# A change to a kernel

A Trainium2 kernel in raw Bass. Each change is traced through the code before it is run; then its result is given, and at the end why.

## The inputs

From the reference program:

~~~python
kernel_name = 'mk_gnn_resnorm_d1_gnn_r8_f1b6d4'
~~~

The reference program's inputs, by name, type and shape:

~~~text
x: float32 [6250, 128]
src: int32 [200000]
dst: int32 [200000]
L0_gnn_Wq: float32 [2, 128, 128]
L0_gnn_bq: float32 [2, 128]
L0_gnn_Wk: float32 [2, 128, 128]
L0_gnn_bk: float32 [2, 128]
L0_gnn_Wv: float32 [2, 128, 128]
L0_gnn_bv: float32 [2, 128]
L0_gnn_Wo: float32 [2, 128, 128]
L0_gnn_bo: float32 [2, 128]
L0_gnn_Wpos: float32 [2, 128, 128]
L0_gnn_bpos: float32 [2, 128]
L0_gnn_Wdeg: float32 [2, 1, 128]
L0_gnn_bdeg: float32 [2, 128]
L0_gnn_ln1_g: float32 [2, 128]
L0_gnn_ln1_b: float32 [2, 128]
L0_gnn_ln2_g: float32 [2, 128]
L0_gnn_ln2_b: float32 [2, 128]
L0_gnn_W1: float32 [2, 128, 512]
L0_gnn_b1: float32 [2, 512]
L0_gnn_W2: float32 [2, 512, 128]
L0_gnn_b2: float32 [2, 128]
~~~

## The kernel

This version passes the check below. Parts that the changes do not touch are left out, as marked.

~~~python
from contextlib import ExitStack
import concourse.bass as bass
from concourse import mybir
ALU = mybir.AluOpType
ACT = mybir.ActivationFunctionType
AX_X = mybir.AxisListType.X
F32 = mybir.dt.float32
I32 = mybir.dt.int32
BF16 = mybir.dt.bfloat16
U8 = mybir.dt.uint8
P = 128
N, D, H, L, FF, E = 6250, 128, 8, 2, 512, 200000
HD = D // H
NT = -(-N // P)
NP = NT * P
LAST = N - (NT - 1) * P
T = 8
CH = T * P
NC = -(-E // CH)
EP = NC * CH
HALF = P // 2
NW = (N - 1) // HALF + 1
QROWS = (NW - 1) * HALF + P
MW = D + H
FC = FF // P
QKV = 3 * D
FAR = 1 << 14
OUTSIDE = 255
LIMIT = 50.0
EPS = 1e-5
RING_KV = 4
WORK = 5
LAG = 2
CPT = -(-P * E // (N * CH))
HG = 28
HEAD_START = 6
OUT_TILES = 6
NEWTON = 3
RSQRT_MAGIC = float(0x5F3759DF)
class Counter:
    def __init__(self, sem):
        self.sem, self.value = sem, 0
class Lane:
    def __init__(self, done):
        self.done, self.queue, self.seen = done, [], {}
        self.before, self.regular, self.general = self.queue, [], []
    def done_point(self):
        return self.done, self.done.value
    def wait(self, *points):
        for counter, value in points:
            if self.seen.get(counter, 0) < value:
                self.seen[counter] = value
                self.queue.append(lambda e, s=counter.sem, v=value: e.wait_ge(s, v))
    def do(self, instruction, *args, after=(), **kw):
        self.wait(*after)
        self.done.value += 1
        self.queue.append(lambda e: instruction(*args, **kw).then_inc(self.done.sem, 1))
        return self.done, self.done.value
    def part(self, last, instruction, *args, after=(), **kw):
        if last:
            return self.do(instruction, *args, after=after, **kw)
        self.wait(*after)
        self.queue.append(lambda e: instruction(*args, **kw))
    def dma(self, counter, start, *args, after=(), **kw):
        self.wait(*after)
        counter.value += 16
        self.queue.append(lambda e: start(*args, **kw).then_inc(counter.sem, 16))
        return counter, counter.value
    def play(self, engine, irregular):
        for step in self.before:
            step(engine)
        is_irregular = engine.value_load(irregular, min_val=0, max_val=2 * NC)
        with engine.If(is_irregular == 0):
            for step in self.regular:
                step(engine)
        with engine.Else():
            for step in self.general:
                step(engine)
class Ring:
    def __init__(self, buffers):
        self.buffers, self.free, self.turn = buffers, [()] * len(buffers), 0
    def take(self):
        i = self.turn % len(self.buffers)
        self.turn += 1
        free, self.free[i] = self.free[i], None
        assert free is not None, "the buffer is still held"
        return i, self.buffers[i], free
def graph_transformer(nc, x, src, dst, Wq, bq, Wk, bk, Wv, bv, Wo, bo, Wpos, bpos, Wdeg, bdeg,
                      ln1_g, ln1_b, ln2_g, ln2_b, W1, b1, W2, b2, out):
    with ExitStack() as ctx:
        def sb(name, shape, dt=F32):
            return ctx.enter_context(nc.sbuf_tensor(name, shape, dt))
        def counter(name):
            return Counter(ctx.enter_context(nc.semaphore(name)))
        kv_table = [nc.dram_tensor(f"kv_table{l}", [NP, 2 * D], F32).ap() for l in range(L)]
        q_table = [nc.dram_tensor(f"q_table{l}", [QROWS, D], F32).ap() for l in range(L)]
        rel_table = nc.dram_tensor("rel_table", [EP], U8).ap()
        win_table = nc.dram_tensor("win_table", [NW, 2], I32).ap()
        x_all = sb("x_all", [P, NT, D])
# ... lines 100 to 109 left out
        work = sb("work", [P, WORK, 5 * P + QKV + MW + 32])
# ... lines 111 to 143 left out
        def carve(size):
            nonlocal n_bufs
            n_bufs += size
            return scratch[:, n_bufs - size:n_bufs]
# ... lines 148 to 151 left out
        accf = acc[:].rearrange("p w m -> p (w m)")
        in_acc = NW * MW // QKV
        def qkv_early(lo, hi):
            mem, first = (accf, 0) if lo < in_acc else (scratch, in_acc)
            return mem[:, (lo - first) * QKV:(hi - first) * QKV].rearrange("p (j n) -> p j n", n=QKV)
        spare = scratch[:, (NT - in_acc) * QKV:]
        src_lo = spare[:, 0:NC * T // 2].bitcast(BF16)
        stat = spare[:, NC * T // 2:NC * T // 2 + 14 * NT]
        deg_w = stat[:, 0:6 * NT]
        hist = kv_ring[:].rearrange("p a b c -> p (a b c)").bitcast(BF16)
# ... lines 162 to 165 left out
        iota_rep = hist[:, 2 * (n_lo + n_hi):3 * n_lo + 2 * n_hi].rearrange("p (v g) -> p v g", g=HG)
        src_hi = hist[:, 3 * n_lo + 2 * n_hi:3 * n_lo + 2 * n_hi + NC * T]
        src_digits = [hist[:, i * n_lo:i * n_lo + 2 * NC * T].bitcast(I32) for i in range(2)]
        by_chunk = sb("by_chunk", [1, 8, NC])
        first_i, last_i, base_i = (by_chunk[:, i, :].bitcast(I32) for i in range(3))
        base = by_chunk[:, 3, :]
        one_row = by_chunk[:, 4:8, :]
        psum = ctx.enter_context(nc.psum_tensor("psum", [P, 8, 512], F32))
        q_edge_ring = Ring([psum[:, 2 * i:2 * i + 2, :].rearrange("p b n -> p (b n)") for i in range(2)])
        sum_ring = Ring([psum[:, 4, 0:MW]])
        node_ring = Ring([psum[:, 5 + i, :] for i in range(3)])
        early_ring = Ring([psum[:, i, :] for i in range(5)])
        sp, pe, act, dve, pool = (Lane(counter(n)) for n in ("sp_done", "pe_done", "act_done", "dve_done", "pool_done"))
        c_const = counter("weights_in")
        c_x = counter("x_in")
        c_src, c_src_any = counter("src_in"), counter("src_in_any_order")
        c_dst, c_bounds = counter("dst_in"), counter("bounds_in")
        c_rel_out = counter("rel_out")
        c_qkv_out = [counter(f"qkv_out{i}") for i in range(WORK)]
        c_q_out, c_kv_out = counter("q_out"), counter("kv_out")
        c_zero = counter("zero_rows_out")
        c_win = counter("win_table_out")
        g_in, g_rows = counter("general_in"), counter("general_gathered")
        g_dve, g_pe, g_act = (counter(f"general_{n}") for n in ("dve", "pe", "act"))
        c_kv = [counter(f"gathered{i}") for i in range(RING_KV)]
        c_rel = [counter(f"rel_in{i}") for i in range(2)]
        c_qwin = [counter(f"q_win_in{i}") for i in range(2)]
        c_self = [counter(f"self_in{i}") for i in range(WORK)]
        c_xin = [counter(f"x_again{i}") for i in range(WORK)]
        c_out = [counter(f"out{i}") for i in range(WORK)]
        x_full = x[0:(NT - 1) * P, :].rearrange("(j p) f -> p j f", p=P)
        pad_x = dve.do(nc.vector.memset, x_all[:, NT - 1, :], 0.0)
        src_any_in = sp.dma(c_src_any, nc.sync.dma_start, src_idx[:], src.rearrange("(p k) -> p k", p=P))
        sp.dma(c_x, nc.sync.dma_start, x_all[:, 0:NT - 1, :], x_full)
        x_in = sp.dma(c_x, nc.sync.dma_start, x_all[0:LAST, NT - 1, :], x[(NT - 1) * P:N, :], after=[pad_x])
        def const(to, what):
            sp.dma(c_const, nc.sync.dma_start, to, what, allow_slow_non_contiguous=True)
        for l in range(L):
            for i, (W, b) in enumerate(((Wq, bq), (Wk, bk), (Wv, bv))):
                const(w_qkv[:, l, i * D:(i + 1) * D], W[l])
                const(b_qkv[:, l, i * D:(i + 1) * D], b[l].partition_broadcast(P))
# ... lines 207 to 209 left out
            const(w_2[:, l, :, :], W2[l].rearrange("(c p) n -> p c n", p=P))
            for i, v in enumerate((bpos, bdeg, ln1_g, ln1_b, ln2_g, ln2_b)):
                const(cols[:, l, i:i + 1], v[l].rearrange("(p a) -> p a", a=1))
            const(cols[:, l, 7:8], Wdeg[l, 0].rearrange("(p a) -> p a", a=1))
# ... lines 214 to 218 left out
        chunks = dst.rearrange("(a c n) -> a c n", a=1, n=CH)
# ... lines 220 to 242 left out
        win_out = act.dma(c_win, nc.scalar.dma_start, win_table.rearrange("(a w) b -> a w b", a=1), win_rows[:], after=[a, b])
        def ws(slot):
            w = work[:, slot, :]
            f = {"row": w[:, 0:P], "col": w[:, P:2 * P], "g": w[:, 2 * P:2 * P + 4 * P], "qkv": w[:, 5 * P:5 * P + QKV]}
            o = 5 * P + QKV
            return f, w[:, o:o + MW], w[:, o + MW:o + MW + 32]
# ... lines 249 to 276 left out
        def rsqrt(v, y, t, after):
            a = dve.do(nc.vector.tensor_scalar, t.bitcast(I32), v.bitcast(I32), 1, None, ALU.logical_shift_right, after=after)
            a = dve.do(nc.vector.tensor_scalar, y.bitcast(I32), t.bitcast(I32), -1.0, RSQRT_MAGIC, ALU.mult, ALU.add, after=[a])
            for _ in range(NEWTON):
                if v.shape[1] == 1:
                    a = dve.do(nc.vector.tensor_scalar, t, y, y, v, ALU.mult, ALU.mult, after=[a])
                else:
                    a = dve.do(nc.vector.tensor_tensor, t, y, y, ALU.mult, after=[a])
                    a = dve.do(nc.vector.tensor_tensor, t, t, v, ALU.mult, after=[a])
                a = dve.do(nc.vector.tensor_scalar, t, t, -0.5, 1.5, ALU.mult, ALU.add, after=[a])
                a = dve.do(nc.vector.tensor_tensor, y, y, t, ALU.mult, after=[a])
            return a
# ... lines 289 to 338 left out
        def transposed(xhat, ring, hT, after, g_col, b_col):
            i, ps, free = ring.take()
            a = pe.do(nc.tensor.transpose, ps[:, 0:P], xhat, ident[:], after=[*after, shapes_in, *free])
            yield
            a = act.do(nc.scalar.activation, hT, ps[:, 0:P], ACT.Identity, scale=g_col, bias=b_col, after=[a, weights_in])
            ring.free[i] = [a]
            yield a
        work_free = [[wz_in]] + [[] for _ in range(WORK - 1)]
        work_turn = [0]
        def take_work():
            s = work_turn[0] % WORK
            work_turn[0] += 1
            return s, work_free[s]
        def early(j):
# ... lines 353 to 367 left out
            a = pe.do(nc.tensor.matmul, ps[:, 0:QKV], f["row"], w_qkv[:, 0, :], start=True, stop=True, after=[a, *free])
# ... lines 369 to 373 left out
            qkv_early_in[j] = pool.do(nc.gpsimd.tensor_tensor, row, row, b_qkv[:, 0, :], ALU.add, after=[a])
        def pipeline(generators, width, between=None):
            waiting, active = list(generators), []
            while waiting or active:
                if waiting and len(active) < width:
                    active.append(waiting.pop(0))
                active = [g for g in active if next(g, True) is not True]
                if between is not None:
                    next(between, None)
        chunk_points = []
        def beside():
            for n, _ in enumerate(h_steps):
                if n == n_steps // 3:
                    chunk_points.extend(chunk_windows())
                yield
                yield
        pipeline([early(j) for j in range(NT)], WORK - 1, beside())
        windows_in, steps_in, plan_in, rel_in, rel_out, src_in = chunk_points
        for _ in h_steps:
            pass
        hist_done = (pe.done, pe.done.value)
        dw = [deg_w[:, i * NT:(i + 1) * NT] for i in range(5)]
        valid, deg, dev, sq, one = dw[0], dw[1], dw[2], dw[3], dw[4]
        a = pool.do(nc.gpsimd.affine_select, out=valid, in_=ones[:, 0:NT], pattern=[[-P, NT]], compare_op=ALU.is_ge,
                                              fill=0.0, base=N - 1, channel_multiplier=-1, after=[shapes_in, part_in])
        b = dve.do(nc.vector.scalar_tensor_tensor, out=deg, in0=counts, scalar=1.0, in1=valid, op0=ALU.add, op1=ALU.mult, after=[a, hist_done, part_in])
        a = dve.do(nc.vector.tensor_reduce, one[:, 0:1], deg, AX_X, ALU.add, after=[b])
        total = psum[:, 7, 0:1]
        a = pe.do(nc.tensor.matmul, total, ones[:], one[:, 0:1], start=True, stop=True, after=[a])
        a = dve.do(nc.vector.tensor_scalar, one[:, 1:2], total, -1.0 / N, None, ALU.mult, after=[a])
        a = dve.do(nc.vector.scalar_tensor_tensor, out=dev, in0=deg, scalar=one[:, 1:2], in1=valid, op0=ALU.add, op1=ALU.mult, after=[a])
        a = dve.do(nc.vector.tensor_tensor, sq, dev, dev, ALU.mult, after=[a])
        a = dve.do(nc.vector.tensor_reduce, one[:, 2:3], sq, AX_X, ALU.add, after=[a])
        a = pe.do(nc.tensor.matmul, total, ones[:], one[:, 2:3], start=True, stop=True, after=[a])
        a = dve.do(nc.vector.tensor_scalar, one[:, 3:4], total, 1.0 / (N - 1), None, ALU.mult, after=[a])
        a = rsqrt(one[:, 3:4], one[:, 4:5], one[:, 5:6], [a])
        a = dve.do(nc.vector.tensor_scalar, one[:, 6:7], one[:, 4:5], one[:, 3:4], 1e-6, ALU.mult, ALU.add, after=[a])
        a = dve.do(nc.vector.reciprocal, one[:, 7:8], one[:, 6:7], after=[a])
        a = dve.do(nc.vector.tensor_scalar, deg_z[:], dev, one[:, 7:8], None, ALU.mult, after=[a])
        a = pe.do(nc.tensor.transpose, psum[0:NT, 7, 0:P], deg_z[:], ident[:], after=[a])
        deg_in = dve.do(nc.vector.tensor_copy, deg_zT[:], psum[0:NT, 7, 0:P], after=[a])
        node_ring.free = [[deg_in]] * 3
        def qkv_tile(l, j, s, xpT, after, ring):
            f, _, _ = ws(s)
            i, ps, free = ring.take()
            a = pe.do(nc.tensor.matmul, ps[:, 0:QKV], xpT, w_qkv[:, l, :], start=True, stop=True, after=[*after, *free])
            yield
            a = dve.do(nc.vector.tensor_tensor, f["qkv"], ps[:, 0:QKV], b_qkv[:, l, :], ALU.add, after=[a])
            ring.free[i] = [a]
            rows_ = slice(j * P, (j + 1) * P)
            c = c_qkv_out[s]
            sp.dma(c, nc.sync.dma_start, q_table[l][rows_, :], f["qkv"][:, 0:D], after=[a])
            a = sp.dma(c, nc.sync.dma_start, kv_table[l][rows_, :], f["qkv"][:, D:QKV])
            work_free[s] = [a]
            tables_out[l].append(a)
        tables_out = [[], []]
        ends = [*range(0, in_acc, OUT_TILES), *range(in_acc, NT, OUT_TILES), NT]
        for lo, hi in zip(ends, ends[1:]):
            for j in range(lo, hi):
                row = qkv_early(j, j + 1)[:, 0, :]
                last = dve.do(nc.vector.scalar_tensor_tensor, out=row, in0=wz[:], scalar=deg_z[:, j:j + 1], in1=row,
                              op0=ALU.mult, op1=ALU.add, after=[deg_in, wz_in, qkv_early_in[j]])
            group, nodes = qkv_early(lo, hi), slice(lo * P, hi * P)
            q = act.dma(c_q_out, nc.scalar.dma_start, q_table[0][nodes, :].rearrange("(j p) n -> p j n", p=P), group[:, :, 0:D], after=[last])
            kv = sp.dma(c_kv_out, nc.sync.dma_start, kv_table[0][nodes, :].rearrange("(j p) n -> p j n", p=P), group[:, :, D:QKV], after=[last])
        tables_out[0] += [q, kv]
        before_edges = [q, kv, last, rel_out, hist_done, plan_in, act.done_point()]
        acc_zero = dve.do(nc.vector.memset, accf, 0.0, after=before_edges)
        lanes = (sp, pe, act, dve, pool)
        for lane in lanes:
            lane.wait(plan_in, steps_in)
        early_free = [p for r in early_ring.free for p in r]
        scratch_free = before_edges
        counters = [v for v in (*[lane.done for lane in lanes], *c_qkv_out, *c_kv, *c_rel, *c_qwin, *c_self, *c_xin, *c_out)]
        snapshot = ([v.value for v in counters], [dict(lane.seen) for lane in lanes], [list(w) for w in work_free],
                    [list(f) for f in node_ring.free], work_turn[0])
        kv_free, rel_free, qwin_free, att_free = [], [], [], []
        prod_free, ok_free, acc_cleared = [], [], []
        acc_in, state = {}, {}
        def begin(queues):
            values, seen, free, node_free, turn = snapshot
            for v, value in zip(counters, values):
                v.value = value
            for lane, s_, queue in zip(lanes, seen, queues):
                lane.seen, lane.queue = dict(s_), queue
            for b in range(WORK):
                work_free[b] = list(free[b])
            work_turn[0] = turn
            node_ring.free = [list(f) for f in node_free]
            for r in (q_edge_ring, sum_ring, onehot_ring, onehotT_ring, msg_ring):
                r.free, r.turn = [early_free + scratch_free] * len(r.buffers), 0
            kv_free[:] = [[hist_done]] * RING_KV
            rel_free[:], qwin_free[:], att_free[:] = [[], []], [[], []], [[], []]
            prod_free[:], ok_free[:], acc_cleared[:] = scratch_free, [], []
            acc_in["last"] = acc_zero
            del tables_out[1][:]
            state.clear()
        def load_rel(c):
            b = c % 2
            r = sp.dma(c_rel[b], nc.sync.dma_start, rel_b[:, b, :], rel_table[c * CH:(c + 1) * CH].partition_broadcast(P),
                       after=[rel_out, *rel_free[b]])
            state[c] = {"rel": r}
        def load_queries(l, c):
            b = c % 2
            def q_load():
                w = nc.sync.value_load(window[0:1, c:c + 1], min_val=0, max_val=NW - 1)
                return nc.sync.dma_start(q_win[:, b, :], q_table[l][bass.ds(w * HALF, P), :])
            state[c]["q"] = sp.dma(c_qwin[b], q_load, after=[windows_in, zeros_out, *tables_out[l], *qwin_free[b]])
        def gather(l, c):
            k = c % RING_KV
            pool.wait(src_in, *tables_out[l], *kv_free[k])
            for t in range(T):
                g = pool.dma(c_kv[k], nc.gpsimd.indirect_dma_start, kv_ring[:, k, t, :], None, kv_table[l],
                    bass.IndirectOffsetOnAxis(ap=src_idx[:, c * T + t:c * T + t + 1], axis=0))
            state.setdefault(("g", c), g)
            state[("g", c)] = g
        def exp_and_ln():
            act.queue.append(lambda e: e.preload_act_table_set("natural_log_exp_and_others"))
        def onehot(c):
            i, s_, free = onehot_ring.take()
            a = dve.do(nc.vector.tensor_tensor, s_, rel[:, c, :].unsqueeze(2).to_broadcast([P, T, P]), iota[:].unsqueeze(1).to_broadcast([P, T, P]),
                ALU.is_equal, after=[rel_in, iota_in, *free])
            state[c].update(S=s_, S_i=i, S_in=a)
        def onehotT(c):
            st = state[c]
            i, sT, free = onehotT_ring.take()
            a = act.do(nc.scalar.activation, sT, rel_b[:, c % 2, :], ACT.Abs, bias=neg_part[:], after=[st["rel"], neg_part_in, *free])
            rel_free[c % 2] = [a]
            a = act.do(nc.scalar.activation, sT, sT, ACT.Relu, bias=1.0, scale=-1.0, after=[a])
            st.update(ST=sT.rearrange("p (m t) -> p m t", t=T), ST_i=i, ST_in=a)
        def spread(c):
            st = state[c]
            i, ps, free = q_edge_ring.take()
            pe.wait(st["ST_in"], st["q"], *free)
            for t in range(T):
                a = pe.part(t == T - 1, nc.tensor.matmul, ps[:, t * P:(t + 1) * P], st["ST"][:, :, t], q_win[:, c % 2, :],
                            start=True, stop=True)
            onehotT_ring.free[st["ST_i"]] = [a]
            qwin_free[c % 2] = [a]
            st.update(qe=ps, qe_i=i, qe_in=a)
        def products(c):
            st = state[c]
            k = c % RING_KV
            a = dve.do(nc.vector.tensor_tensor, prod.rearrange("p (t d) -> p t d", t=T), st["qe"].rearrange("p (t d) -> p t d", t=T),
                                                 kv_ring[:, k, :, 0:D], ALU.mult,
                       after=[st["qe_in"], state[("g", c)], *prod_free])
            q_edge_ring.free[st["qe_i"]] = [a]
            st.update(prod_in=a)
        def scores(c):
            st = state[c]
            b = c % 2
            a = dve.do(nc.vector.tensor_reduce, att[:, b, :, :].rearrange("p t h -> p (t h)"),
                                                 prod.rearrange("p (g d) -> p g d", d=HD), AX_X, ALU.add,
                       after=[st["prod_in"], *att_free[b]])
            prod_free[:] = [a]
            d = dve.do(nc.vector.tensor_tensor, att_ok[:], att[:, b], att[:, b], ALU.is_equal, after=[a, *ok_free])
            a = dve.do(nc.vector.tensor_scalar, att_clip[:], att[:, b], -LIMIT, LIMIT, ALU.max, ALU.min, after=[a, *ok_free])
            a = dve.do(nc.vector.tensor_tensor, att[:, b], att_clip[:], att_ok[:], ALU.mult, after=[a, d])
            ok_free[:] = [a]
            st.update(att_in=a)
        def weights_of(c):
            st = state[c]
            b = c % 2
            mi, m_, free = msg_ring.take()
            a = act.do(nc.scalar.activation, m_[:, :, D:MW], att[:, b], ACT.Exp, after=[st["att_in"], *free])
            att_free[b] = [a]
            st.update(m=m_, m_i=mi, ex_in=a)
        def messages(c):
            st = state[c]
            m_ = st["m"]
            k = c % RING_KV
            a = dve.do(nc.vector.tensor_tensor, m_[:, :, 0:D].rearrange("p t (h d) -> p t h d", d=HD),
                kv_ring[:, k, :, D:2 * D].rearrange("p t (h d) -> p t h d", d=HD),
                m_[:, :, D:MW].unsqueeze(3).to_broadcast([P, T, H, HD]), ALU.mult, after=[st["ex_in"]])
            kv_free[k] = [a]
            i, ps, free = sum_ring.take()
            pe.wait(a, st["S_in"], *free)
            for t in range(T):
                b = pe.part(t == T - 1, nc.tensor.matmul, ps, st["S"][:, t, :], m_[:, t, :], start=t == 0, stop=t == T - 1)
            onehot_ring.free[st["S_i"]] = [b]
            msg_ring.free[st["m_i"]] = [b]
            st.update(sum=ps, sum_i=i, sum_in=b)
        def accumulate(c):
            st = state.pop(c)
            def add():
                w = nc.vector.value_load(window[0:1, c:c + 1], min_val=0, max_val=NW - 1)
                row = acc[:, bass.ds(w, 1), :].rearrange("p a m -> p (a m)")
                return nc.vector.tensor_tensor(row, row, st["sum"], ALU.add)
            a = dve.do(add, after=[st["sum_in"], acc_in["last"], *acc_cleared])
            acc_in["last"] = a
            sum_ring.free[st["sum_i"]] = [a]
        def statistics(j, tiny, after):
            a = dve.do(nc.vector.bn_stats, tiny[:, 0:6], x_all[:, j, :], after=after)
            return dve.do(nc.vector.bn_aggr, tiny[:, 6:8], tiny[:, 0:6], after=[a])
        def normalised(j, tiny, to, a):
            mean, v, y, t = (tiny[:, i:i + 1] for i in (6, 8, 9, 10))
            a = act.do(nc.scalar.activation, v, tiny[:, 7:8], ACT.Identity, bias=small[:, 0:1], after=[a, small_in])
            a = act.do(nc.scalar.activation, t, v, ACT.Ln, after=[a])
            a = act.do(nc.scalar.activation, y, t, ACT.Exp, scale=-0.5, after=[a])
            a = act.do(nc.scalar.activation, t, y, ACT.Square, after=[a])
            a = act.do(nc.scalar.activation, t, t, ACT.Copy, scale=v, after=[a])
            a = act.do(nc.scalar.activation, t, t, ACT.Identity, scale=-0.5, bias=small[:, 1:2], after=[a])
            a = act.do(nc.scalar.activation, y, y, ACT.Copy, scale=t, after=[a])
            yield
            a = dve.do(nc.vector.tensor_scalar, to, x_all[:, j, :], mean, y, ALU.subtract, ALU.mult, after=[a])
            yield a
        def node_tile(l, j):
            s, free = take_work()
            f, own, tiny = ws(s)
            rows_ = slice(j * P, (j + 1) * P)
            sp.dma(c_self[s], nc.sync.dma_start, f["qkv"][:, 0:D], q_table[l][rows_, :], after=[*tables_out[l], *free])
            a = sp.dma(c_self[s], nc.sync.dma_start, f["qkv"][:, D:QKV], kv_table[l][rows_, :])
            yield
            yield
            sa, sok = tiny[:, 16:16 + H], tiny[:, 24:24 + H]
            a = dve.do(nc.vector.tensor_tensor, f["row"], f["qkv"][:, 0:D], f["qkv"][:, D:2 * D], ALU.mult, after=[a])
            a = dve.do(nc.vector.tensor_reduce, sa, f["row"].rearrange("p (h d) -> p h d", d=HD), AX_X, ALU.add, after=[a])
            b = dve.do(nc.vector.tensor_tensor, sok, sa, sa, ALU.is_equal, after=[a])
            a = dve.do(nc.vector.tensor_scalar, sa, sa, -LIMIT, LIMIT, ALU.max, ALU.min, after=[a, b])
            a = dve.do(nc.vector.tensor_tensor, sa, sa, sok, ALU.mult, after=[a, b])
            a = act.do(nc.scalar.activation, own[:, D:MW], sa, ACT.Exp, after=[a])
            yield
            a = dve.do(nc.vector.tensor_tensor, own[:, 0:D].rearrange("p (h d) -> p h d", d=HD),
                                                 f["qkv"][:, 2 * D:QKV].rearrange("p (h d) -> p h d", d=HD),
                                                 own[:, D:MW].unsqueeze(2).to_broadcast([P, H, HD]), ALU.mult, after=[a])
            yield
            i, ps, free = node_ring.take()
            parts = [(ident, acc[:, 2 * j, :])]
            if j > 0:
                parts.append((down, acc[:, 2 * j - 1, :]))
            if 2 * j + 1 < NW:
                parts.append((up, acc[:, 2 * j + 1, :]))
            pe.wait(a, acc_in["last"], *free)
            pe.part(False, nc.tensor.matmul, ps[:, 0:MW], ident[:], own, start=True, stop=False)
            for n, (m_, what) in enumerate(parts):
                a = pe.part(n == len(parts) - 1, nc.tensor.matmul, ps[:, 0:MW], m_[:], what, start=False,
                            stop=n == len(parts) - 1)
            yield
            if l + 1 < L:
                done = slice(max(2 * j - 1, 0), 2 * j + 1 if j < NT - 1 else NW)
                b = act.do(nc.scalar.memzero, acc[:, done, :], after=[a])
                acc_cleared[:] = [b]
            den = tiny[:, 0:H]
            b = dve.do(nc.vector.tensor_scalar, den, ps[:, D:MW], 1e-16, None, ALU.mult, after=[a])
            b = dve.do(nc.vector.tensor_tensor, den, den, ps[:, D:MW], ALU.add, after=[b])
            b = dve.do(nc.vector.reciprocal, den, den, after=[b])
            a = dve.do(nc.vector.tensor_tensor, f["row"].rearrange("p (h d) -> p h d", d=HD),
                                                 ps[:, 0:D].rearrange("p (h d) -> p h d", d=HD),
                                                 den.unsqueeze(2).to_broadcast([P, H, HD]), ALU.mult, after=[b])
            node_ring.free[i] = [a]
            yield
            i, ps, free = node_ring.take()
            a = pe.do(nc.tensor.transpose, ps[:, 0:P], f["row"], ident[:], after=[a, *free])
            yield
            a = act.do(nc.scalar.copy, f["col"], ps[:, 0:P], after=[a])
# ... lines 629 to 641 left out
            i, ps, free = node_ring.take()
            pe.wait(a, *free)
            for n in range(FC):
                a = pe.part(n == FC - 1, nc.tensor.matmul, ps[:, n * P:(n + 1) * P], w_1[:, l, n * P:(n + 1) * P], f["col"],
# ... lines 646 to 658 left out
            yield
            a = dve.do(nc.vector.tensor_tensor, x_all[:, j, :], x_all[:, j, :], ps[:, 0:D], ALU.add, after=[a])
            node_ring.free[i] = [a]
            if l + 1 < L:
                b = statistics(j, tiny, [a])
                for a in normalised(j, tiny, f["row"], b):
                    yield
                for a in transposed(f["row"], node_ring, f["col"], [a], cols[:, l + 1, 2:3], cols[:, l + 1, 3:4]):
                    yield
                b = act.do(nc.scalar.activation, f["g"][0:NT, 0:D], w_deg[:], ACT.Copy, scale=ident[0:NT, j:j + 1], after=[a])
                yield
                i, ps, free = node_ring.take()
                pe.part(False, nc.tensor.matmul, ps[:, 0:P], w_pos[:, l + 1, :], f["col"], start=True, stop=False, after=[a, *free])
                pe.part(False, nc.tensor.matmul, ps[:, 0:P], ident[:], f["col"], start=False, stop=False)
                a = pe.do(nc.tensor.matmul, ps[:, 0:P], f["g"][0:NT, 0:D], deg_zT[:], start=False, stop=True, after=[b])
                yield
                a = act.do(nc.scalar.activation, f["row"], ps[:, 0:P], ACT.Identity, bias=cols[:, l + 1, 6:7], after=[a])
                node_ring.free[i] = [a]
                yield
                yield from qkv_tile(l + 1, j, s, f["row"], [a], node_ring)
            else:
                n = P if j < NT - 1 else LAST
                b = sp.dma(c_xin[s], nc.sync.dma_start, f["row"][0:n, :], x[j * P:j * P + n, :], after=[a])
                yield
                yield
                a = dve.do(nc.vector.tensor_tensor, x_all[0:n, j, :], x_all[0:n, j, :], f["row"][0:n, :], ALU.add, after=[a, b])
                b = statistics(j, tiny, [a])
                for a in normalised(j, tiny, f["col"], b):
                    yield
                a = sp.dma(c_out[s], nc.sync.dma_start, out[j * P:j * P + n, :], f["col"][0:n, :], after=[a])
                work_free[s] = [a]
        def outputs_written():
            sp.wait(*[(c, c.value) for c in (*c_out, *c_qkv_out)], rel_out, zeros_out, win_out)
        DVE_OPS = 11
        def general_edges(l):
            any_S, any_ST, any_dst_b = onehot_ring.buffers[0], onehotT_ring.buffers[0], onehot_ring.buffers[1]
            any_dst_b = any_dst_b.rearrange("p t j -> p (t j)").bitcast(I32)
            any_msg, any_q, any_sum = msg_ring.buffers[0], q_edge_ring.buffers[0], sum_ring.buffers[0]
            rows_in = kv_ring[:, 0, :, :]
            q0, score = q_win[:, 0, :], att[:, 0]
            N_IN = 5
            def load_steps(e):
                n = general_n[e]
                window_number = e.alloc_register(f"window_number{l}")
                with e.Fori(0, NC) as c:
                    chunk = e.snap(c)
                    w0 = e.value_load(window[0:1, bass.ds(chunk, 1)], min_val=0, max_val=NW - 1)
                    count = e.value_load(passes[0:1, bass.ds(chunk, 1)], min_val=1, max_val=NT)
                    e.reg_mov(window_number, w0)
                    with e.Fori(0, count):
                        e.wait_ge(g_dve.sem, e.snap(n) * DVE_OPS + 1)
                        w = e.snap(window_number, min_val=0, max_val=NW - 1)
                        edges = bass.ds(chunk * CH, CH)
                        for to, what in ((any_idx[:], src[edges].rearrange("(p t) -> p t", p=P)),
                                         (any_dst[:], dst[edges].rearrange("(p t) -> p t", p=P)),
                                         (any_dst_b, dst[edges].partition_broadcast(P)),
                                         (any_win[:], win_table[bass.ds(w, 1), :].rearrange("a b -> (a b)").partition_broadcast(P)),
                                         (q0, q_table[l][bass.ds(w * HALF, P), :])):
                            e.dma_start(to, what).then_inc(g_in.sem, 16)
                        e.reg_add(window_number, window_number, 2)
                        e.reg_add(n, n, 1)
            def over_steps(e, body):
                n = general_n[e]
                total = e.value_load(steps[0:1, 0:1], min_val=NC, max_val=NC + NW)
                with e.Fori(0, total):
                    body(e, e.snap(n))
            def gather_step(e, n):
                e.wait_ge(g_in.sem, n * (16 * N_IN) + 16 * N_IN)
                e.reg_add(general_n[e], general_n[e], 1)
                for t in range(T):
                    e.indirect_dma_start(rows_in[:, t, :], None, kv_table[l],
                                         bass.IndirectOffsetOnAxis(ap=any_idx[:, t:t + 1], axis=0)).then_inc(g_rows.sem, 16)
            def product_step(e, n):
                e.wait_ge(g_dve.sem, n * DVE_OPS + 5)
                e.wait_ge(g_in.sem, n * (16 * N_IN) + 16 * N_IN)
                ST = any_ST.rearrange("p (m t) -> p m t", t=T)
                for t in range(T):
                    last = e.matmul(any_q[:, t * P:(t + 1) * P], ST[:, :, t], q0, start=True, stop=True)
                last.then_inc(g_pe.sem, 1)
                e.wait_ge(g_dve.sem, n * DVE_OPS + 11)
                for t in range(T):
                    last = e.matmul(any_sum, any_S[:, t, :], any_msg[:, t, :], start=t == 0, stop=t == T - 1)
                last.then_inc(g_pe.sem, 1)
                e.reg_add(general_n[e], general_n[e], 1)
            def exp_step(e, n):
                e.wait_ge(g_dve.sem, n * DVE_OPS + 10)
                e.activation(any_msg[:, :, D:MW], score, ACT.Exp).then_inc(g_act.sem, 1)
                e.reg_add(general_n[e], general_n[e], 1)
            def vector_step(e, n):
                done = [1]
                def op(instruction, *args):
                    instruction(*args).then_inc(g_dve.sem, 1)
                    done[0] += 1
                    e.wait_ge(g_dve.sem, n * DVE_OPS + done[0])
                e.wait_ge(g_in.sem, n * (16 * N_IN) + 16 * N_IN)
                op(e.tensor_copy, any_base[:], any_win[:, 0:1])
                op(e.tensor_scalar, any_rel[:], any_dst[:], any_base[:], None, ALU.subtract)
                op(e.tensor_tensor, any_S, any_rel[:].unsqueeze(2).to_broadcast([P, T, P]),
                   iota[:].unsqueeze(1).to_broadcast([P, T, P]), ALU.is_equal)
# ... lines 758 to 760 left out
                op(e.tensor_tensor, prod.rearrange("p (t d) -> p t d", t=T), any_q.rearrange("p (t d) -> p t d", t=T),
                   rows_in[:, :, 0:D], ALU.mult)
                op(e.tensor_reduce, score.rearrange("p t h -> p (t h)"), prod.rearrange("p (g d) -> p g d", d=HD), AX_X, ALU.add)
                op(e.tensor_tensor, att_ok[:], score, score, ALU.is_equal)
                op(e.tensor_scalar, score, score, -LIMIT, LIMIT, ALU.max, ALU.min)
                op(e.tensor_tensor, score, score, att_ok[:], ALU.mult)
                e.wait_ge(g_act.sem, n + 1)
                op(e.tensor_tensor, any_msg[:, :, 0:D].rearrange("p t (h d) -> p t h d", d=HD),
                   rows_in[:, :, D:2 * D].rearrange("p t (h d) -> p t h d", d=HD),
                   any_msg[:, :, D:MW].unsqueeze(3).to_broadcast([P, T, H, HD]), ALU.mult)
                e.wait_ge(g_pe.sem, n * 2 + 2)
                e.reg_add(general_n[e], general_n[e], 1)
                w = e.value_load(any_win[0:1, 1:2], min_val=0, max_val=NW - 1)
                row = acc[:, bass.ds(w, 1), :].rearrange("p a m -> p (a m)")
                op(e.tensor_tensor, row, row, any_sum, ALU.add)
            start = [windows_in, steps_in, win_out, zeros_out, acc_zero, *tables_out[l], *acc_cleared, *early_free,
                     *[lane.done_point() for lane in (pe, act, dve)]]
            for lane, body in ((sp, load_steps), (pool, gather_step), (pe, product_step), (act, exp_step), (dve, vector_step)):
                lane.wait(*start)
                if l == 0:
                    lane.queue.append(general_begin)
                if lane is sp:
                    lane.queue.append(load_steps)
                else:
                    lane.queue.append(lambda e, body=body: over_steps(e, body))
            acc_in["last"] = dve.do(nc.vector.memset, any_base[:], 0.0)
        general_n = {}
        def general_begin(e):
            general_n[e] = e.alloc_register("general_step")
            e.reg_mov(general_n[e], 0)
        begin([lane.general for lane in lanes])
        dve.queue.append(lambda e: e.memset(any_base[:], 0.0).then_inc(g_dve.sem, 1))
        for l in range(L):
            exp_and_ln()
            general_edges(l)
            pipeline([node_tile(l, j) for j in range(NT)], WORK - 1)
        outputs_written()
        begin([lane.regular for lane in lanes])
        for l in range(L):
            active, waiting = [], [node_tile(l, j) for j in range(NT)]
            def advance():
                active[:] = [g for g in active if next(g, True) is not True]
            exp_and_ln()
            for c in range(RING_KV):
                gather(l, c)
            for c in range(2):
                load_rel(c)
                load_queries(l, c)
            for c in range(2):
                onehotT(c)
                load_rel(c + 2)
            spread(0)
            load_queries(l, 2)
            onehot(0)
            for c in range(NC):
                if c + 1 < NC:
                    spread(c + 1)
                products(c)
                scores(c)
                weights_of(c)
                if c + 2 < NC:
                    onehotT(c + 2)
                if c + 3 < NC:
                    load_queries(l, c + 3)
                if c + 4 < NC:
                    load_rel(c + 4)
                if c + 1 < NC:
                    onehot(c + 1)
                advance()
                if c > 0:
                    accumulate(c - 1)
                messages(c)
                if c + RING_KV < NC:
                    gather(l, c + RING_KV)
                if c == NC - 1:
                    accumulate(c)
                elif c - LAG - CPT >= 0 and (c - LAG) % CPT == 0 and waiting and len(active) < WORK - 1:
                    active.append(waiting.pop(0))
                advance()
            while active or waiting:
                if waiting and len(active) < WORK - 1:
                    active.append(waiting.pop(0))
                advance()
            state.clear()
        outputs_written()
        with nc.Block() as block:
            block.sync(lambda e: sp.play(e, irregular[0:1, 0:1]))
            block.tensor(lambda e: pe.play(e, irregular[0:1, 0:1]))
            block.scalar(lambda e: act.play(e, irregular[0:1, 0:1]))
            block.vector(lambda e: dve.play(e, irregular[0:1, 0:1]))
            block.gpsimd(lambda e: pool.play(e, irregular[0:1, 0:1]))
_PARAMS = ["Wq", "bq", "Wk", "bk", "Wv", "bv", "Wo", "bo", "Wpos", "bpos", "Wdeg", "bdeg",
           "ln1_g", "ln1_b", "ln2_g", "ln2_b", "W1", "b1", "W2", "b2"]
def kernel(**inputs):
# ... lines 855 to 863 left out
    args = [nc.dram_tensor(f"in_{k}", a.shape, mybir.dt.from_np(a.dtype), kind="ExternalInput").ap()
            for k, a in arrays.items()]
    args.append(nc.dram_tensor("out_0", (N, D), F32, kind="ExternalOutput").ap())
# ... lines 867 to 870 left out
~~~

## The check

Each version is built for the chip and then run in the instruction-level simulator with its race detector on. The run must end, and the outputs must be finite and agree with the reference within bounds. A version can fail by a data race, a semaphore race, a deadlock, NaN or inf, wrong values, a read of memory that it has not written, or a refusal by the build. The simulator fills memory that was never written with NaN and refuses most reads of bytes that still belong to an earlier tile.

## Change 1, to the kernel above

~~~diff
--- before.py
+++ after.py
@@ -30,7 +30,8 @@
 EPS = 1e-5
 RING_KV = 4
 WORK = 5
-LAG = 2
+LAG = 1
+EARLY = 2
 CPT = -(-P * E // (N * CH))
 HG = 28
 HEAD_START = 6
@@ -181,8 +182,8 @@
         c_src, c_src_any = counter("src_in"), counter("src_in_any_order")
         c_dst, c_bounds = counter("dst_in"), counter("bounds_in")
         c_rel_out = counter("rel_out")
-        c_qkv_out = [counter(f"qkv_out{i}") for i in range(WORK)]
-        c_q_out, c_kv_out = counter("q_out"), counter("kv_out")
+        c_q_out, c_kv_out = ([counter(f"{n}_out{i}") for i in range(WORK)] for n in ("q", "kv"))
+        c_tables = [counter(f"first_tables_out{i}") for i in range(4)]
         c_zero = counter("zero_rows_out")
         c_win = counter("win_table_out")
         g_in, g_rows = counter("general_in"), counter("general_gathered")
@@ -421,30 +422,34 @@
             a = dve.do(nc.vector.tensor_tensor, f["qkv"], ps[:, 0:QKV], b_qkv[:, l, :], ALU.add, after=[a])
             ring.free[i] = [a]
             rows_ = slice(j * P, (j + 1) * P)
-            c = c_qkv_out[s]
-            sp.dma(c, nc.sync.dma_start, q_table[l][rows_, :], f["qkv"][:, 0:D], after=[a])
-            a = sp.dma(c, nc.sync.dma_start, kv_table[l][rows_, :], f["qkv"][:, D:QKV])
-            work_free[s] = [a]
-            tables_out[l].append(a)
-        tables_out = [[], []]
+            kv = sp.dma(c_kv_out[s], nc.sync.dma_start, kv_table[l][rows_, :], f["qkv"][:, D:QKV], after=[a])
+            q = sp.dma(c_q_out[s], nc.sync.dma_start, q_table[l][rows_, :], f["qkv"][:, 0:D])
+            work_free[s] = [q, kv]
+            kv_out[l].append(kv)
+            q_out[l].append(q)
+        q_out, kv_out = [[], []], [[], []]
         ends = [*range(0, in_acc, OUT_TILES), *range(in_acc, NT, OUT_TILES), NT]
+        groups = []
         for lo, hi in zip(ends, ends[1:]):
             for j in range(lo, hi):
                 row = qkv_early(j, j + 1)[:, 0, :]
                 last = dve.do(nc.vector.scalar_tensor_tensor, out=row, in0=wz[:], scalar=deg_z[:, j:j + 1], in1=row,
                               op0=ALU.mult, op1=ALU.add, after=[deg_in, wz_in, qkv_early_in[j]])
-            group, nodes = qkv_early(lo, hi), slice(lo * P, hi * P)
-            q = act.dma(c_q_out, nc.scalar.dma_start, q_table[0][nodes, :].rearrange("(j p) n -> p j n", p=P), group[:, :, 0:D], after=[last])
-            kv = sp.dma(c_kv_out, nc.sync.dma_start, kv_table[0][nodes, :].rearrange("(j p) n -> p j n", p=P), group[:, :, D:QKV], after=[last])
-        tables_out[0] += [q, kv]
-        before_edges = [q, kv, last, rel_out, hist_done, plan_in, act.done_point()]
+            groups.append((lo, hi, last))
+        for to, cols_, points, c in ((kv_table[0], slice(D, QKV), kv_out[0], c_tables[0:2]), (q_table[0], slice(0, D), q_out[0], c_tables[2:4])):
+            for n, (lo, hi, a) in enumerate(groups):
+                lane, start = ((sp, nc.sync.dma_start), (act, nc.scalar.dma_start))[n % 2]
+                points.append(lane.dma(c[n % 2], start, to[lo * P:hi * P, :].rearrange("(j p) n -> p j n", p=P),
+                                       qkv_early(lo, hi)[:, :, cols_], after=[a]))
+            points[:] = points[-2:]
+        before_edges = [*q_out[0], *kv_out[0], last, rel_out, hist_done, plan_in, act.done_point()]
         acc_zero = dve.do(nc.vector.memset, accf, 0.0, after=before_edges)
         lanes = (sp, pe, act, dve, pool)
         for lane in lanes:
             lane.wait(plan_in, steps_in)
         early_free = [p for r in early_ring.free for p in r]
         scratch_free = before_edges
-        counters = [v for v in (*[lane.done for lane in lanes], *c_qkv_out, *c_kv, *c_rel, *c_qwin, *c_self, *c_xin, *c_out)]
+        counters = [v for v in (*[lane.done for lane in lanes], *c_q_out, *c_kv_out, *c_kv, *c_rel, *c_qwin, *c_self, *c_xin, *c_out)]
         snapshot = ([v.value for v in counters], [dict(lane.seen) for lane in lanes], [list(w) for w in work_free],
                     [list(f) for f in node_ring.free], work_turn[0])
         kv_free, rel_free, qwin_free, att_free = [], [], [], []
@@ -466,7 +471,7 @@
             rel_free[:], qwin_free[:], att_free[:] = [[], []], [[], []], [[], []]
             prod_free[:], ok_free[:], acc_cleared[:] = scratch_free, [], []
             acc_in["last"] = acc_zero
-            del tables_out[1][:]
+            del q_out[1][:], kv_out[1][:]
             state.clear()
         def load_rel(c):
             b = c % 2
@@ -478,10 +483,10 @@
             def q_load():
                 w = nc.sync.value_load(window[0:1, c:c + 1], min_val=0, max_val=NW - 1)
                 return nc.sync.dma_start(q_win[:, b, :], q_table[l][bass.ds(w * HALF, P), :])
-            state[c]["q"] = sp.dma(c_qwin[b], q_load, after=[windows_in, zeros_out, *tables_out[l], *qwin_free[b]])
+            state[c]["q"] = sp.dma(c_qwin[b], q_load, after=[windows_in, zeros_out, *q_out[l], *qwin_free[b]])
         def gather(l, c):
             k = c % RING_KV
-            pool.wait(src_in, *tables_out[l], *kv_free[k])
+            pool.wait(src_in, *kv_out[l], *kv_free[k])
             for t in range(T):
                 g = pool.dma(c_kv[k], nc.gpsimd.indirect_dma_start, kv_ring[:, k, t, :], None, kv_table[l],
                     bass.IndirectOffsetOnAxis(ap=src_idx[:, c * T + t:c * T + t + 1], axis=0))
@@ -561,6 +566,7 @@
                 return nc.vector.tensor_tensor(row, row, st["sum"], ALU.add)
             a = dve.do(add, after=[st["sum_in"], acc_in["last"], *acc_cleared])
             acc_in["last"] = a
+            acc_in["chunks"] = c + 1
             sum_ring.free[st["sum_i"]] = [a]
         def statistics(j, tiny, after):
             a = dve.do(nc.vector.bn_stats, tiny[:, 0:6], x_all[:, j, :], after=after)
@@ -581,7 +587,8 @@
             s, free = take_work()
             f, own, tiny = ws(s)
             rows_ = slice(j * P, (j + 1) * P)
-            sp.dma(c_self[s], nc.sync.dma_start, f["qkv"][:, 0:D], q_table[l][rows_, :], after=[*tables_out[l], *free])
+            n_real = P if j < NT - 1 else LAST
+            sp.dma(c_self[s], nc.sync.dma_start, f["qkv"][:, 0:D], q_table[l][rows_, :], after=[*q_out[l], *kv_out[l], *free])
             a = sp.dma(c_self[s], nc.sync.dma_start, f["qkv"][:, D:QKV], kv_table[l][rows_, :])
             yield
             yield
@@ -596,7 +603,12 @@
             a = dve.do(nc.vector.tensor_tensor, own[:, 0:D].rearrange("p (h d) -> p h d", d=HD),
                                                  f["qkv"][:, 2 * D:QKV].rearrange("p (h d) -> p h d", d=HD),
                                                  own[:, D:MW].unsqueeze(2).to_broadcast([P, H, HD]), ALU.mult, after=[a])
-            yield
+            x_in_again = None
+            if l == L - 1:
+                x_in_again = sp.dma(c_xin[s], nc.sync.dma_start, f["qkv"][0:n_real, 0:D], x[j * P:j * P + n_real, :], after=[a])
+            yield
+            while acc_in["chunks"] < min(CPT * (j + 1) + LAG, NC):
+                yield
             i, ps, free = node_ring.take()
             parts = [(ident, acc[:, 2 * j, :])]
             if j > 0:
@@ -677,18 +689,15 @@
                 yield
                 yield from qkv_tile(l + 1, j, s, f["row"], [a], node_ring)
             else:
-                n = P if j < NT - 1 else LAST
-                b = sp.dma(c_xin[s], nc.sync.dma_start, f["row"][0:n, :], x[j * P:j * P + n, :], after=[a])
-                yield
-                yield
-                a = dve.do(nc.vector.tensor_tensor, x_all[0:n, j, :], x_all[0:n, j, :], f["row"][0:n, :], ALU.add, after=[a, b])
+                n = n_real
+                a = dve.do(nc.vector.tensor_tensor, x_all[0:n, j, :], x_all[0:n, j, :], f["qkv"][0:n, 0:D], ALU.add, after=[a, x_in_again])
                 b = statistics(j, tiny, [a])
                 for a in normalised(j, tiny, f["col"], b):
                     yield
                 a = sp.dma(c_out[s], nc.sync.dma_start, out[j * P:j * P + n, :], f["col"][0:n, :], after=[a])
                 work_free[s] = [a]
         def outputs_written():
-            sp.wait(*[(c, c.value) for c in (*c_out, *c_qkv_out)], rel_out, zeros_out, win_out)
+            sp.wait(*[(c, c.value) for c in (*c_out, *c_q_out, *c_kv_out)], rel_out, zeros_out, win_out)
         DVE_OPS = 11
         def general_edges(l):
             any_S, any_ST, any_dst_b = onehot_ring.buffers[0], onehotT_ring.buffers[0], onehot_ring.buffers[1]
@@ -773,7 +782,7 @@
                 w = e.value_load(any_win[0:1, 1:2], min_val=0, max_val=NW - 1)
                 row = acc[:, bass.ds(w, 1), :].rearrange("p a m -> p (a m)")
                 op(e.tensor_tensor, row, row, any_sum, ALU.add)
-            start = [windows_in, steps_in, win_out, zeros_out, acc_zero, *tables_out[l], *acc_cleared, *early_free,
+            start = [windows_in, steps_in, win_out, zeros_out, acc_zero, *q_out[l], *kv_out[l], *acc_cleared, *early_free,
                      *[lane.done_point() for lane in (pe, act, dve)]]
             for lane, body in ((sp, load_steps), (pool, gather_step), (pe, product_step), (act, exp_step), (dve, vector_step)):
                 lane.wait(*start)
@@ -784,6 +793,7 @@
                 else:
                     lane.queue.append(lambda e, body=body: over_steps(e, body))
             acc_in["last"] = dve.do(nc.vector.memset, any_base[:], 0.0)
+            acc_in["chunks"] = NC
         general_n = {}
         def general_begin(e):
             general_n[e] = e.alloc_register("general_step")
@@ -798,6 +808,7 @@
         begin([lane.regular for lane in lanes])
         for l in range(L):
             active, waiting = [], [node_tile(l, j) for j in range(NT)]
+            acc_in["chunks"] = 0
             def advance():
                 active[:] = [g for g in active if next(g, True) is not True]
             exp_and_ln()
@@ -834,7 +845,7 @@
                     gather(l, c + RING_KV)
                 if c == NC - 1:
                     accumulate(c)
-                elif c - LAG - CPT >= 0 and (c - LAG) % CPT == 0 and waiting and len(active) < WORK - 1:
+                elif waiting and len(active) < WORK - 1 and c + EARLY >= CPT * (NT - len(waiting) + 1) + LAG:
                     active.append(waiting.pop(0))
                 advance()
             while active or waiting:
~~~

### Trace

1. The hunks in order.
- Constants: `LAG` 2 to 1, new `EARLY = 2`.
- Semaphores: five `c_qkv_out` and two single counters become `c_q_out[5]`, `c_kv_out[5]`, `c_tables[4]`.
- `qkv_tile`: kv store first, then q, each on its own counter; both in `work_free[s]`; `tables_out` splits into `q_out` and `kv_out`.
- First tables: nine or so groups stored after the loop, alternating sp and act, kv then q.
- `counters`, `begin`, `load_queries`, `gather`, `outputs_written`, `start`: renamed lists.
- `accumulate`, `general_edges`, layer loop: `acc_in["chunks"]`.
- `node_tile`: `n_real`; in the last layer x is loaded again into `f["qkv"][0:n_real, 0:D]`; a loop of yields on the chunk count; the final add reads that slice instead of `f["row"]`, and two yields go.
- Schedule: tiles start `EARLY` chunks sooner.

2. Numbers. `CPT` = ceil(128*200000 / (6250*1024)) = 4 exactly. `NC` = 196, `NT` = 49, `NW` = 98, `MW` = 136, `QKV` = 384. `in_acc` = 98*136 // 384 = 34.

3. First tables. `ends` is 0, 6, 12, 18, 24, 30, 34, 40, 46, 49, so there are nine groups, n = 0..8. kv: even n on sp with `c_tables[0]`, five DMAs, final value 80; odd n on act with `c_tables[1]`, four DMAs, final value 64. q: sp with `c_tables[2]` to 80, act with `c_tables[3]` to 64. Does a wait on one DMA of a shared counter get met by others? `points[:] = points[-2:]` keeps n = 7 (value 64) and n = 8 (value 80), the full totals on each counter. Every increment must have arrived, so the DMA rule that only the full count means landed data is met. `before_edges` includes all four points, so the memset of `accf` waits for the group reads.

4. Are the source rows ready for act and sp? Each DMA has `after=[a]` with `a` the group's last DVE point. The DVE counter rises by one per instruction in a FIFO engine, so that value covers every row of the group.

5. `qkv_tile`. The q store has no `after`, but it follows the kv store on sp, whose sequencer has already waited for `a`. `work_free[s] = [q, kv]` waits on both counters; the next user of slot s takes both. `begin` restores both families of counters from the snapshot for either branch. Nothing is lost there. The semaphore total rises by 7, with about 56 visible `counter` objects against the 256 on the core, of which some are reserved.

6. Consumers. `gather` reads only `kv_table`, and waits for `kv_out[l]`. `load_queries` reads only `q_table`, and waits for `q_out[l]`. `node_tile` reads both and waits for both. In layer 1 each list has 49 points over five counters; the highest value for each counter is included, so all tiles' stores are covered.

7. The chunk gate. For j = 0 the bound is min(4+1, 196) = 5: chunks 0..4 are added. For j = 20 it is 85. For j = 47 it is 193; for j = 48, 197 is clipped to 196. `accumulate(c-1)` sets `chunks` to c, and the last `accumulate(195)` sets 196, so the loop of yields ends. Could tile 0 start too late or too early? Start rule: c + 2 >= 4*(49-49+1)+1 = 5, so c = 3. It then passes its loads and the product, and stays at the gate until 5. The general branch sets `chunks` to `NC` before its pipeline. No endless build loop follows.

8. Is `LAG = 1` enough for the data? Tile j's edges end near 4096*(j+1), the chunk boundary 4(j+1); one more chunk of 1024 edges gives slack against a spread of a few hundred. The test that sets `irregular` is in the left-out `chunk_windows`, so how it uses `LAG` is not visible. For edges in destination order the slack appears adequate.

9. The new x load. Writer: `x_in_again = sp.dma(c_xin[s], nc.sync.dma_start, f["qkv"][0:n_real, 0:D], ...after=[a])`. Does it overrun readers of the old q? `f["row"]` was made from `f["qkv"][:, 0:D]` on DVE before `a`, and the V read is `a` itself. Both are complete when sp issues the load. This direction is safe.

10. Who else writes those bytes before the final add? `ws` gives `"g": w[:, 2 * P:2 * P + 4 * P]`, columns 256 to 767, and `"qkv": w[:, 5 * P:5 * P + QKV]`, columns 640 to 1023. They share columns 640 to 767, which is the last quarter of `g` and exactly `f["qkv"][:, 0:D]`.

11. Is that quarter of `g` used in between? The FFN loop `for n in range(FC)` with FC = 4 fills `ps[:, n * P:(n + 1) * P]`, 512 columns of hidden values. `w_2` is loaded as four 128-row chunks. The hidden values must sit in SBUF for the second product, since TensorE cannot read PSUM. The evacuating lines are in the left-out part of `node_tile`, so their exact form is not shown; however `g` is 4*P wide, the size of this result, and its only printed use takes just D columns. In the earlier code the overlap was harmless: q was dead by then, `qkv` was rewritten only after the FFN, and x came into `f["row"]` after the FFN's result.

12. Does anything order the DMA with the FFN write? The only use of `x_in_again` is `after=[a, x_in_again]` on the final DVE add, after the second FFN product. `c_xin[s]` is waited for nowhere else in the tile on a printed line. The FFN chain depends on node sums through PE, DVE and act counters, none of which sp raises on completion of this DMA. The DMA write and the write of g's fourth quarter are thus unordered, as are the DMA write and PE's read of that quarter as a matmul operand.

13. What do values do? If the DMA lands early, as is likely, FFN hidden values replace x, and the add takes the last hidden quarter instead of x: also wrong output. If it lands late it damages the FFN operand. The race exists on every schedule since no semaphore path covers it.

14. Remaining places. The next occupant of slot s waits for the out store, whose chain includes the final add, so the slot reuse is ordered. In the last tile `n_real` = 106 rows, matching the `x` rows. `node_ring` has three buffers held over short spans by at most four tiles; tiles leave the gate eight advances apart in steady state and five at the end. With hidden yields the hold cannot be fully counted, but no printed line lengthens it.

15. Weighing. The table split, its counters and the chunk gate hold on the printed lines. The x reload aliases the FFN hidden buffer with no wait between them. The race detector should report the SBUF conflict between the sync-queue DMA and the FFN's access in layer 1 before the comparison of outputs; wrong values would be the second symptom. The remaining doubt is that the FFN evacuation lines are not shown.

Verdict before the run: it fails with a data race (chance of passing: 6 in 100).

### Result

The version failed with a data race.

~~~text
RaceCondition: Single-core race (core 0)
WRITE(work) without proper synchronization with prior op WRITE(work) that updates x_again1 to 160, but this WRITE only waited on x_again1 >= 144. The prior op is SDMA packets on HWDGE queue of SP (qSPDynamicHW) engines 0,1 (#1227 on engine 0).
Prior Instruction I-8249 :  SP DMACopy wait:S[dve_done]>=5311 out=[dt.float32@work_set+1832:[[5960, 106], [1, 128]]] in=[dt.float32@in_x_set+786432:[[128, 106], [1, 128]]] queue=qSPDynamicHW mode=Copy oob_is_err=True cce_op=AluOpType.bypass single_packet=False ant_dge_precooked=True  update:S[x_again1]+=16
Current Instruction I-31376 : ACT Activation out=[dt.float32@work_set+1832:[[5960, 128], [1, 128]]] in=[dt.float32@psum_set+3456:[[4096, 128], [1, 128]], dt.float32@cols_set+23:[[24, 128], [1, 1]], 1, 0] func=ActivationFunctionType.Gelu  update:S[act_done]++1
~~~

## Trying a fix

Steps 10 to 12 found it: x_again1 reaching 160 marks the 106-row reload at work+1832, slot 1 column 640. The Gelu activation writes those bytes from psum+3456, knowing only x_again1 >= 144. The reload needs dead columns outside g: the K columns, 768 to 895.

~~~diff
--- before.py
+++ after.py
@@ -606,5 +606,5 @@
             x_in_again = None
             if l == L - 1:
-                x_in_again = sp.dma(c_xin[s], nc.sync.dma_start, f["qkv"][0:n_real, 0:D], x[j * P:j * P + n_real, :], after=[a])
+                x_in_again = sp.dma(c_xin[s], nc.sync.dma_start, f["qkv"][0:n_real, D:2 * D], x[j * P:j * P + n_real, :], after=[a])
             yield
             while acc_in["chunks"] < min(CPT * (j + 1) + LAG, NC):
@@ -691,5 +691,5 @@
             else:
                 n = n_real
-                a = dve.do(nc.vector.tensor_tensor, x_all[0:n, j, :], x_all[0:n, j, :], f["qkv"][0:n, 0:D], ALU.add, after=[a, x_in_again])
+                a = dve.do(nc.vector.tensor_tensor, x_all[0:n, j, :], x_all[0:n, j, :], f["qkv"][0:n, D:2 * D], ALU.add, after=[a, x_in_again])
                 b = statistics(j, tiny, [a])
                 for a in normalised(j, tiny, f["col"], b):
~~~

K is read only by the first product of the tile, and the reload waits for a later DVE point. The final add waits for the load, and the output store holds the slot until then. No buffer, count or wait is added. The left-out FFN lines likely use only g, row and col. A hidden second fault could sit in the chunk gate or the irregular test with LAG = 1, but the race was reported at the last tile, so this weighs little. Chance of passing: 90 in 100.

The patched version passed the check.

The pass confirms that the reload and the add no longer meet the FFN's writes; the patched version was not run on a chip. The patch cures the fault, adds no order and keeps the early reload. The forecast guesses that the left-out FFN lines use only `g`, `row` and `col`; the pass supports this for the K columns. The V columns, `2 * D:QKV`, would likely serve too, since the reload waits for V's last printed reader. The two hunks were tested only together.

## Why change 1 failed

The deciding rule is the DMA one in the Trainium skill: data has landed only once the full semaphore increment has arrived. The earlier kernel was protected by loading x into `f["row"]` only after the second FFN product.

A chip can be harmed if the copy lands before the Gelu or before the second FFN product has read `g`. Only a copy that lands after that read does no harm, and nothing ensures it.

The trace in hindsight. Steps 10 to 12 decided it: the overlap, then the absence of any wait. The message settles step 11, which inferred the FFN write to `g` from left-out lines: it is the Gelu.

Step 1 is false in "tiles start `EARLY` chunks sooner". The old rule starts tile 0 at c = 6 and the new one at c = 3, so the start is three chunks sooner: two from `EARLY` and one from the smaller `LAG`.

Step 13 leaves out one case: a copy that lands after PE has read `g` gives right values, although the race is still there. That PE reads `g` there is inferred from left-out lines.

Steps 12 and 13 go too far in ruling out every semaphore path for every tile. The Trainium skill states that a DMA's semaphore increment lands only after every earlier write from the same DMA engine. For most tiles inside the chunk loop, `load_rel` and `load_queries` still issue later loads on sp, and ACT and PE wait for them; such a wait, where it comes before the Gelu, also covers the reload. Where the Gelu falls among them is in left-out lines. Tile 48 starts after the loop and has no such loads behind its reload, and it is the tile that the message reports.

Step 7 is false in "stays at the gate until 5". Tile 0 starts in trip 3 and first tests the gate on its fifth resume, the trailing `advance()` of trip 5, when `accumulate(4)` has already set 5.

Step 14 is false in "five at the end". Tile 48 would need c = 195, where the `elif` is not reached, so it starts after the loop. If tile 47 starts on time and fewer than four tiles are active when the loop ends, the gap is nine advances.

Step 8's slack rests on the unseen `chunk_windows`; the pass of the patched version supports it for these inputs only.

To carry over. When a load is moved earlier into a slice of a hand-carved work buffer, compute the column range of every view that overlaps it. Check that each access to the shared bytes is ordered with the load, and that nothing writes over the loaded data before its last read; an order that puts the Gelu after the load would not have kept it from overwriting x.
